# A change to a kernel

A Trainium2 kernel in raw Bass. Each change is traced through the code before it is run; then its result is given, and at the end why.

## The inputs

The reference program's inputs, by name, type and shape:

~~~text
x: float32 [4, 512, 128]
cond_1024: float32 [4, 128]
ctx_1024: float32 [4, 77, 128]
L0_xcond_attn1_wq: float32 [128, 1024]
L0_xcond_attn1_wk: float32 [128, 1024]
L0_xcond_attn1_wv: float32 [128, 1024]
L0_xcond_attn1_wo: float32 [1024, 128]
L0_xcond_attn1_bo: float32 [128]
L0_xcond_attn2_wq: float32 [128, 1024]
L0_xcond_attn2_wk: float32 [128, 1024]
L0_xcond_attn2_wv: float32 [128, 1024]
L0_xcond_attn2_wo: float32 [1024, 128]
L0_xcond_attn2_bo: float32 [128]
L0_xcond_ff_w1: float32 [128, 1024]
L0_xcond_ff_b1: float32 [1024]
L0_xcond_ff_w2: float32 [512, 128]
L0_xcond_ff_b2: float32 [128]
L0_xcond_norm1_w: float32 [128, 256]
L0_xcond_norm1_b: float32 [256]
L0_xcond_norm2_w: float32 [128, 256]
L0_xcond_norm2_b: float32 [256]
L0_xcond_norm3_w: float32 [128, 256]
L0_xcond_norm3_b: float32 [256]
L0_ffn_ln_g: float32 [128]
L0_ffn_ln_b: float32 [128]
L0_ffn_Wq: float32 [128, 1024]
L0_ffn_Wk: float32 [128, 1024]
L0_ffn_Wv: float32 [128, 1024]
L0_ffn_q_scale: float32 [16, 1, 64]
L0_ffn_k_scale: float32 [16, 1, 64]
L0_ffn_Wo: float32 [1024, 128]
L0_ffn_gate_w: float32 [128, 8]
L0_ffn_gate_b: float32 [8]
L0_ffn_w1: float32 [8, 128, 512]
L0_ffn_b1: float32 [8, 512]
L0_ffn_w2: float32 [8, 512, 128]
L0_ffn_b2: float32 [8, 128]
L1_xcond_W: float32 [128, 128]
L1_xcond_kernel: float32 [256, 384]
L1_xcond_recurrent_kernel: float32 [128, 384]
L1_xcond_bias: float32 [384]
L1_ffn_gate_w: float32 [8, 128]
L1_ffn_w1: float32 [8, 128, 512]
L1_ffn_w2: float32 [8, 512, 128]
~~~

## The kernel

This version passes the check below. Parts that the changes do not touch are left out, as marked.

~~~python
import math
from contextlib import ExitStack
import concourse.bass as bass
from concourse import mybir
F32 = mybir.dt.float32
BF16 = mybir.dt.bfloat16
U32 = mybir.dt.uint32
ALU = mybir.AluOpType
ACT = mybir.ActivationFunctionType
AX = mybir.AxisListType
P = 128
B = 4
S = 512
NT = S // P
CTX = 77
CPAD = 96
NP = 8
HD = 64
E = 8
FC = 4
TOPK = 2 * S // E
EPS, EPS_L2 = 1e-5, 1e-12
QK_SCALE = 10.0
BANK = 512
# ... lines 25 to 34 left out
        self.sem, self.base = sem, 0
def layer_norm(nc, ln, name, src, eps_sb, ident, rows_out=None, cols_out=None, scale=None, shift=None,
               add_to=None, gain_rows=None, bias_rows=None, per=NT):
    n_tiles = B * per
    with ExitStack() as ctx:
        def sb(n, shape):
            return ctx.enter_context(nc.sbuf_tensor(f"{name}_{n}", shape, F32))
# ... lines 42 to 44 left out
        tp = [ctx.enter_context(nc.psum_tensor(f"{name}_tp{b}", [P, S], F32)) for b in range(B)] if cols_out else None
        block = ctx.enter_context(nc.Block())
# ... lines 47 to 94 left out
def wait_positive(eng, sem, n):
    if not isinstance(n, int) or n > 0:
        eng.wait_ge(sem, n)
def turns(eng, turn):
    for pair in range(NP):
        turn(pair)
def attention(nc, spent, name, h_cols, y, wqkv, wo, ident, out_bias=None, masks=None, norm=None, q_scale=1.0, on_pool=None):
    causal = masks is not None
    U = 2 * NT
# ... lines 104 to 109 left out
    def tokens(b):
        return h_cols[:, b * S:(b + 1) * S]
    with ExitStack() as ctx:
        def sb(n, shape, dt=F32):
            return ctx.enter_context(nc.sbuf_tensor(f"{name}_{n}", shape, dt))
        def pb(n):
            return ctx.enter_context(nc.psum_tensor(f"{name}_{n}", [P, S], F32))
        def sem(n):
            return cleared(nc, spent, f"{name}_{n}")
        w_sb, wo_sb = sb("w_sb", [P, 3, P]), sb("wo_sb", [P, P])
        q_sb, k_sb, v_sb = sb("q_sb", [P, S]), sb("k_sb", [P, S]), sb("v_sb", [P, NT, P])
        probs, probs_t = sb("probs", [P, 4, S]), sb("probs_t", [P, 4, NT, P])
        o_sb = sb("o_sb", [P, S])
        negmax, total, rtotal = sb("negmax", [P, U]), sb("total", [P, U]), sb("rtotal", [P, U])
        sc = [pb(f"sc{i}") for i in range(4)]
        pt = [pb(f"pt{i}") for i in range(2)]
        ot, vb = pb("ot"), pb("vb")
        s_w, s_wo = sem("w"), sem("wo")
        s_pq, s_pk, s_pv = sem("pq"), sem("pk"), sem("pv")
        s_qe, s_ke, s_ve = sem("qe"), sem("ke"), sem("ve")
        s_sc, s_max, s_exp, s_rt, s_pn = sem("sc"), sem("max"), sem("exp"), sem("rt"), sem("pn")
        s_pt, s_pte, s_ot, s_oe, s_wd, s_y = sem("pt"), sem("pte"), sem("ot"), sem("oe"), sem("wd"), sem("y")
        s_y0 = sem("y0")
        if norm is not None:
            ones_half, qk_gain, eps_l2 = norm
            sq, rnorm = sb("sq", [P, 2, S]), sb("rnorm", [P, 2, S])
            s_sq, s_ss, s_ln, s_rn = sem("sq"), sem("ss"), sem("ln"), sem("rn")
        block = ctx.enter_context(nc.Block())
        if on_pool is not None:
            @block.gpsimd
            def _(pool):
                on_pool(pool)
# ... lines 142 to 150 left out
        def _(pe):
            def project_qk(it, pair, b):
                wait_positive(pe, s_w, pair * 16 + 16)
                wait_positive(pe, s_exp, it * U - 2)
                pe.matmul(sc[0][:], w_sb[:, 0, :], tokens(b), start=True, stop=True).then_inc(s_pq, 1)
                pe.matmul(sc[1][:], w_sb[:, 1, :], tokens(b), start=True, stop=True).then_inc(s_pk, 1)
            def project_v(it, b):
# ... lines 158 to 162 left out
            def square_sums(it):
                wait_positive(pe, s_exp, it * U)
                for i in range(2):
                    wait_positive(pe, s_sq, it * 2 + i + 1)
                    for j in range(2):
                        half = slice(HD * j, HD * j + HD)
                        last = pe.matmul(sc[2 + i][half, :], ones_half[half, half], sq[half, i, :], start=True, stop=True,
                                         tile_position=(HD * j, HD * j))
                    last.then_inc(s_ss, 1)
            def project_out(it, pair):
# ... lines 173 to 177 left out
            def scores(it, n):
# ... lines 179 to 193 left out
            def turn_probs(it, n):
# ... lines 195 to 201 left out
            def values(it, n):
# ... lines 203 to 251 left out
        def _(act):
            act.preload_act_table_set("natural_log_exp_and_others")
            def take_qk(it):
                if norm is None:
# ... lines 256 to 258 left out
                    act.activation(k_sb[:], sc[1][:], ACT.Copy).then_inc(s_ke, 1)
                else:
                    for i, projected in enumerate((s_pq, s_pk)):
                        wait_positive(act, projected, it + 1)
                        act.activation(sq[:, i, :], sc[i][:], ACT.Square).then_inc(s_sq, 1)
            def norms(it):
                for i in range(2):
                    wait_positive(act, s_ss, it * 2 + i + 1)
                    wait_positive(act, (s_qe, s_ke)[i], it)
                    act.activation(rnorm[:, i, :], sc[2 + i][:], ACT.Ln, bias=eps_l2[i],
                                   scale=(q_scale ** -2, 1.0)[i]).then_inc(s_ln, 1)
                    wait_positive(act, s_ln, it * 2 + i + 1)
                    act.activation(rnorm[:, i, :], rnorm[:, i, :], ACT.Exp, scale=-0.5).then_inc(s_rn, 1)
            def exponentials(it, u):
                wait_positive(act, s_max, it * U + u + 1)
                act.activation(probs[:, u % 4, 0:keys(u // 2)], sc[u % 4][:, 0:keys(u // 2)], ACT.Exp,
                               bias=negmax[:, u:u + 1], accum_out=total[:, u:u + 1]).then_inc(s_exp, 1)
            def take_turned(it, u):
                wait_positive(act, s_pt, it * U + u + 1)
                act.activation(probs_t[:, u % 4, 0:ktiles(u // 2), :],
                               pt[u % 2][:, 0:ktiles(u // 2) * P].rearrange("p (t q) -> p t q", q=P),
                               ACT.Copy).then_inc(s_pte, 1)
            def take_v(it):
                wait_positive(act, s_pv, it + 1)
                act.activation(v_sb[:], vb[:].rearrange("p (t d) -> p t d", d=P), ACT.Copy).then_inc(s_ve, 1)
            def turn(pair):
                for b in range(B):
                    it = pair * B + b
                    final = isinstance(pair, int) and it == NP * B - 1
                    if norm is not None:
                        take_v(it)
                    exponentials(it, 0)
                    exponentials(it, 1)
                    exponentials(it, 2)
                    if norm is None:
                        take_v(it)
                        exponentials(it, 3)
                        take_turned(it, 0)
                    else:
                        take_turned(it, 0)
                        exponentials(it, 3)
                    take_turned(it, 1)
                    exponentials(it, 4)
                    exponentials(it, 5)
                    take_turned(it, 2)
                    take_turned(it, 3)
                    exponentials(it, 6)
                    exponentials(it, 7)
                    take_turned(it, 4)
                    take_turned(it, 5)
                    if not final:
                        take_qk(it + 1)
                    take_turned(it, 6)
                    take_turned(it, 7)
                    if not final and norm is not None:
                        norms(it + 1)
            take_qk(0)
            if norm is not None:
                norms(0)
            turns(act, turn)
        @block.vector
        def _(dve):
            def maximum(it, u):
                wait_positive(dve, s_sc, it * U + u + 1)
                dve.tensor_reduce(negmax[:, u:u + 1], sc[u % 4][:, 0:keys(u // 2)], axis=AX.X, op=ALU.max,
                                  negate=True).then_inc(s_max, 1)
            def normalise(it, u):
                wait_positive(dve, s_exp, it * U + u + 1)
                dve.reciprocal(rtotal[:, u:u + 1], total[:, u:u + 1]).then_inc(s_rt, 1)
                wait_positive(dve, s_rt, it * U + u + 1)
                row = probs[:, u % 4, 0:keys(u // 2)]
                dve.tensor_scalar(row, row, rtotal[:, u:u + 1], None, ALU.mult).then_inc(s_pn, 1)
            def scale_qk(it, pair):
                for i, (to, done) in enumerate(((q_sb, s_qe), (k_sb, s_ke))):
                    wait_positive(dve, s_rn, it * 2 + i + 1)
                    dve.scalar_tensor_tensor(out=to[:], in0=sc[i][:], scalar=qk_gain[i][:, bass.ds(pair, 1)],
                                             in1=rnorm[:, i, :], op0=ALU.mult, op1=ALU.mult).then_inc(done, 1)
            def add_out(it, b):
                wait_positive(dve, s_wd, it + 1)
                wait_positive(dve, s_y, it + 1 - B)
                out = y[:, b * NT:(b + 1) * NT, :]
                dve.tensor_tensor(out, out, ot[:].rearrange("p (t d) -> p t d", d=P), ALU.add).then_inc(s_y, 1)
            def turn(pair):
                for b in range(B):
                    it = pair * B + b
                    first = isinstance(pair, int) and it == 0
                    final = isinstance(pair, int) and it == NP * B - 1
                    maximum(it, 0)
                    maximum(it, 1)
                    normalise(it, 0)
                    maximum(it, 2)
                    normalise(it, 1)
                    maximum(it, 3)
                    if not first:
                        add_out(it - 1, (b - 1) % B)
                    normalise(it, 2)
                    normalise(it, 3)
                    maximum(it, 4)
                    maximum(it, 5)
                    normalise(it, 4)
                    normalise(it, 5)
                    maximum(it, 6)
                    maximum(it, 7)
                    normalise(it, 6)
                    normalise(it, 7)
                    wait_positive(dve, s_ot, it + 1)
                    dve.tensor_copy(o_sb[:], ot[:]).then_inc(s_oe, 1)
                    if not final and norm is not None:
                        scale_qk(it + 1, pair if b + 1 < B else pair + 1)
            if out_bias is None:
                dve.memset(y[:], 0.0).then_inc(s_y0, 1)
                dve.wait_ge(s_y0, 1)
            else:
                dve.tensor_tensor(y[:], y[:], out_bias.rearrange("p (a d) -> p a d", a=1).broadcast_to([P, B * NT, P]),
                                  ALU.add).then_inc(s_y0, 1)
                dve.wait_ge(s_y0, 1)
            if norm is not None:
                scale_qk(0, 0)
# ... lines 377 to 387 stand in the diff
        def pb(n):
            return ctx.enter_context(nc.psum_tensor(f"{name}_{n}", [P, S], F32))
        def sem(n):
# ... lines 391 to 600 stand in the diff
        def sb(n, shape):
            return ctx.enter_context(nc.sbuf_tensor(f"ctab_{n}", shape, F32))
        def pb(n):
            return ctx.enter_context(nc.psum_tensor(f"ctab_{n}", [P, BANK], F32))
        def sem(n):
            return cleared(nc, spent, f"ctab_{n}")
        k_sb, v_sb = sb("k_sb", [P, 2, B, CTX]), sb("v_sb", [P, 2, B, CTX])
        pk, pv = pb("pk"), pb("pv")
        pa, po = [pb("pa0"), pb("pa1")], [pb("po0"), pb("po1")]
        s_k, s_v, s_kt, s_vt, s_a, s_o, s_at, s_ot = (sem(n) for n in ("k", "v", "kt", "vt", "a", "o", "at", "ot"))
        block = ctx.enter_context(nc.Block())
        context = ctx_cols.rearrange("p (b s) -> p b s", s=CPAD)[:, :, 0:CTX]
        n_out = B * CTX
        def by_key(bank):
            return bank[:, 0:n_out].rearrange("p (b s) -> p b s", s=CTX)
        @block.sync
        def _(sp):
            for h in range(H):
                sp.wait_ge(s_ot, h + 1)
                sp.dma_start(scratch[:, h * CTX:(h + 1) * CTX, :].rearrange("b k n -> k b n"), raw[:, :, h, :]).then_inc(s_raw, 16)
        @block.tensor
        def _(pe):
            def project(pair):
                wait_positive(pe, s_kt, pair)
                pe.wait_ge(s_w["wk"], 16)
                pe.matmul(by_key(pk), w_sb["wk"][:, pair, :], context, start=True, stop=True).then_inc(s_k, 1)
                wait_positive(pe, s_vt, pair)
                pe.wait_ge(s_w["wv"], 16)
                pe.matmul(by_key(pv), w_sb["wv"][:, pair, :], context, start=True, stop=True).then_inc(s_v, 1)
            project(0)
            for pair in range(NP):
                slot = pair % 2
                pe.wait_ge(s_kt, pair + 1)
                pe.wait_ge(s_w["wq"], 16)
                wait_positive(pe, s_at, 2 * pair)
                for j in range(2):
                    pe.matmul(pa[j][:, 0:n_out], w_sb["wq"][HD * j:HD * j + HD, pair, :],
                              k_sb[HD * j:HD * j + HD, slot, :, :].rearrange("p b s -> p (b s)"), start=True, stop=True).then_inc(s_a, 1)
                pe.wait_ge(s_vt, pair + 1)
                pe.wait_ge(s_w["wo"], 16)
                wait_positive(pe, s_ot, 2 * pair)
                for b in range(B):
                    for j in range(2):
                        last = pe.matmul(po[j][0:CTX, b * P:(b + 1) * P], v_sb[HD * j:HD * j + HD, slot, b, :],
                                         w_sb["wo"][HD * j:HD * j + HD, pair, :], start=True, stop=True)
                last.then_inc(s_o, 1)
                if pair + 1 < NP:
                    project(pair + 1)
        @block.scalar
        def _(act):
            for pair in range(NP):
                act.wait_ge(s_k, pair + 1)
                wait_positive(act, s_a, 2 * pair - 2)
                act.activation(k_sb[:, pair % 2, :, :], by_key(pk), ACT.Copy, scale=q_scale).then_inc(s_kt, 1)
                act.wait_ge(s_o, pair + 1)
                for j in range(2):
                    act.activation(raw[:, :, 2 * pair + j, :], po[j][0:CTX, :].rearrange("p (b n) -> p b n", n=P), ACT.Copy).then_inc(s_ot, 1)
        @block.vector
        def _(dve):
            dve.memset(outs[:, :, H * CTX // P, :], 0.0)
            for pair in range(NP):
                dve.wait_ge(s_v, pair + 1)
                wait_positive(dve, s_o, pair - 1)
                dve.tensor_copy(v_sb[:, pair % 2, :, :], by_key(pv)).then_inc(s_vt, 1)
                for j in range(2):
                    dve.wait_ge(s_a, 2 * pair + j + 1)
                    dve.tensor_copy(keys[:, :, 2 * pair + j, :], by_key(pa[j])).then_inc(s_at, 1)
def context_attention(nc, spent, name, h_cols, y, keys, outs, s_outs, ident, out_bias):
    H = 2 * NP
    NTT = B * NT
    HALF = H // 2 * CTX
    CHUNKS = -(-H * CTX // P)
    with ExitStack() as ctx:
        def sb(n, shape):
            return ctx.enter_context(nc.sbuf_tensor(f"{name}_{n}", shape, F32))
        def sem(n):
            return cleared(nc, spent, f"{name}_{n}")
        probs, probs_t = sb("probs", [P, 3, CHUNKS * P]), sb("probs_t", [P, 2, CHUNKS, P])
        top, total, rtotal = sb("top", [P, 2, H // 2]), sb("total", [P, 2, H // 2]), sb("rtotal", [P, 2, H // 2])
        shifted = sb("shifted", [P, 2, HALF])
        sc = [ctx.enter_context(nc.psum_tensor(f"{name}_sc{i}", [P, 2 * BANK], F32)) for i in range(2)]
        pt = [ctx.enter_context(nc.psum_tensor(f"{name}_pt{i}", [P, BANK], F32)) for i in range(3)]
        po = ctx.enter_context(nc.psum_tensor(f"{name}_po", [P, BANK], F32))
        s_sc, s_top, s_shift, s_exp, s_total, s_rt, s_pn, s_pt, s_pte, s_po, s_y, s_y0, s_pad = (
            sem(n) for n in ("sc", "top", "shift", "exp", "total", "rt", "pn", "pt", "pte", "po", "y", "y0", "pad"))
        block = ctx.enter_context(nc.Block())
        def scored(u):
            return sc[u % 2][:].rearrange("p (k w) -> p k w", w=BANK)[:, :, 0:4 * CTX].rearrange("p k (h s) -> p k h s", s=CTX)
# ... lines 689 to 692 left out
        def half_of(u):
            return probs[:, u // 2 % 3, u % 2 * HALF:(u % 2 + 1) * HALF]
        @block.tensor
        def _(pe):
            def scores(i):
                for half in range(2):
                    u = 2 * i + half
                    wait_positive(pe, s_shift, u - 1)
                    for k in range(2):
                        h = half * H // 2 + k * H // 4
                        last = pe.matmul(sc[u % 2][:, k * BANK:k * BANK + 4 * CTX], h_cols[:, i * P:(i + 1) * P],
                                         keys[:, i // NT, h:h + 4, :].rearrange("p h s -> p (h s)"), start=True, stop=True)
                    last.then_inc(s_sc, 1)
            def turn_probs(i):
                pe.wait_ge(s_pn, 2 * i + 2)
                for c in range(CHUNKS):
                    if c % 4 == 0:
                        wait_positive(pe, s_pte, 3 * (i - 1) + c // 4 + 1)
                    last = pe.transpose(pt[c // 4][:, c % 4 * P:(c % 4 + 1) * P], probs[:, i % 3, c * P:(c + 1) * P], ident)
                    if c % 4 == 3 or c == CHUNKS - 1:
                        last.then_inc(s_pt, 1)
            def project_out(i):
                pe.wait_ge(s_pte, 3 * i + 3)
                if i % NT == 0:
                    wait_positive(pe, s_y, i // NT)
# ... lines 718 to 748 left out
        def _(pool):
            pool.memset(probs[:, :, H * CTX:CHUNKS * P], 0.0).then_inc(s_pad, 1)
            for u in range(2 * NTT):
                pool.wait_ge(s_rt, u + 1)
                row = heads(half_of(u))
# ... lines 754 to 756 left out
        def _(dve):
# ... lines 758 to 768 left out
            def reciprocals(u):
                dve.wait_ge(s_total, u + 1)
                wait_positive(dve, s_pn, u - 1)
                dve.reciprocal(rtotal[:, u % 2, :], total[:, u % 2, :]).then_inc(s_rt, 1)
            def add_out(b):
                dve.wait_ge(s_po, b + 1)
                out = y[:, b * NT:(b + 1) * NT, :]
                dve.tensor_tensor(out, out, po[:].rearrange("p (t d) -> p t d", d=P), ALU.add).then_inc(s_y, 1)
# ... lines 777 to 790 left out
def feed_forward(nc, spent, h_cols, x, y, w1, b1, w2, b2_rows):
    with ExitStack() as ctx:
        def sb(n, shape):
            return ctx.enter_context(nc.sbuf_tensor(f"ff_{n}", shape, F32))
        def pb(n):
            return ctx.enter_context(nc.psum_tensor(f"ff_{n}", [P, S], F32))
        def sem(n):
            return cleared(nc, spent, f"ff_{n}")
# ... lines 799 to 801 left out
        s_w, s_up, s_gelu, s_hid, s_down, s_y, s_y0 = (sem(n) for n in ("w", "up", "gelu", "hid", "down", "y", "y0"))
        block = ctx.enter_context(nc.Block())
        @block.sync
        def _(sp):
            sp.dma_start(w1_sb[:], w1).then_inc(s_w, 16)
            sp.dma_start(b1_sb[:], b1).then_inc(s_w, 16)
            sp.dma_start(w2_sb[:], w2).then_inc(s_w, 16)
# ... lines 809 to 856 left out
def first_experts(nc, spent, name, h_cols, acc, gates, w1, b1, w2):
    RING = 3
    with ExitStack() as ctx:
        def pb(n):
            return ctx.enter_context(nc.psum_tensor(f"{name}_{n}", [P, S], F32))
        def sb(n, *shape):
            return ctx.enter_context(nc.sbuf_tensor(f"{name}_{n}", [P, *shape], F32))
        def sem(n):
            return cleared(nc, spent, f"{name}_{n}")
        w1_sb, w2_sb, b1_sb, hidden = sb("w1", RING, FC * P), sb("w2", RING, FC, P), sb("b1", E, FC), sb("hidden", 2, FC, S)
        up, down = [pb("up0"), pb("up1")], [pb("down0"), pb("down1")]
        s_w, s_b1 = [sem(f"w{i}") for i in range(RING)], sem("b1")
        s_up, s_gelu, s_down, s_acc = sem("up"), sem("gelu"), sem("down"), sem("acc")
        block = ctx.enter_context(nc.Block())
        tokens = h_cols.rearrange("p (b s) -> p b s", s=S)[:, :, 0:P]
        @block.sync
        def _(sp):
            sp.dma_start(b1_sb[:], b1.rearrange("e p n -> p e n")).then_inc(s_b1, 16)
            for e in range(E):
                wait_positive(sp, s_down, e - RING + 1)
                sp.dma_start(w1_sb[:, e % RING, :], w1[e]).then_inc(s_w[e % RING], 16)
                sp.dma_start(w2_sb[:, e % RING, :, :], w2[e]).then_inc(s_w[e % RING], 16)
# ... lines 879 to 917 left out
def best_experts(nc, name, h_cols, h_rows, acc, gw, ident, numbers, scratch, w1, w2):
    NTT, UNITS, RING = B * NT, E * B, 8
    with ExitStack() as ctx:
        def sb(n, shape, dt=F32):
            return ctx.enter_context(nc.sbuf_tensor(f"{name}_{n}", shape, dt))
        def pb(n):
            return ctx.enter_context(nc.psum_tensor(f"{name}_{n}", [P, S], F32))
        def sem(n):
            return ctx.enter_context(nc.semaphore(f"{name}_{n}"))
        logits, shifted, expd, probs = (sb(n, [P, NTT, E]) for n in ("logits", "shifted", "expd", "probs"))
        top, total, rtotal = (sb(n, [P, NTT]) for n in ("top", "total", "rtotal"))
# ... lines 929 to 934 left out
        fetched, tokens = sb("fetched", [P, RING, P]), sb("tokens", [P, 2, TOPK])
# ... lines 936 to 938 left out
        s_w, s_fetch = [sem(f"w{k}") for k in range(2)], [sem(f"fetch{k}") for k in range(RING)]
# ... lines 940 to 943 left out
        block = ctx.enter_context(nc.Block())
# ... lines 945 to 1089 left out
def gating(nc, name, h_cols, gates, gw, gb_rows, ident, acc, b2, per=NT):
    NTT = B * per
    with ExitStack() as ctx:
        def sb(n, shape):
            return ctx.enter_context(nc.sbuf_tensor(f"{name}_{n}", shape, F32))
        def pb(n):
            return ctx.enter_context(nc.psum_tensor(f"{name}_{n}", [P, S], F32))
        def sem(n):
            return ctx.enter_context(nc.semaphore(f"{name}_{n}"))
        logits, shifted = sb("logits", [P, NTT, E]), sb("shifted", [P, NTT, E])
        expd = sb("expd", [P, NTT, E])
        top, total, rtotal = sb("top", [P, NTT]), sb("total", [P, NTT]), sb("rtotal", [P, NTT])
        lg = pb("lg")
        tp = [pb(f"tp{i}") for i in range(4)]
        s_lg, s_step, s_exp, s_g, s_tp, s_ev, s_mm = (sem(n) for n in ("lg", "step", "exp", "g", "tp", "ev", "mm"))
        g3 = gates[:, 0:NTT * E].rearrange("p (t e) -> p t e", e=E)
        gates_t = sb("gates_t", [E, NTT * P])
        block = ctx.enter_context(nc.Block())
# ... lines 1108 to 1122 left out
        def _(act):
            act.wait_ge(s_step, 3)
            act.activation(expd[:], shifted[:], ACT.Exp).then_inc(s_exp, 1)
        @block.vector
        def _(dve):
# ... lines 1128 to 1135 left out
            if gb_rows is not None:
                bias = gb_rows.rearrange("p (a e) -> p a e", a=1).broadcast_to([P, NTT, E])
# ... lines 1138 to 1155 left out
def recurrence_tables(nc, name, ctx_t, ctx_k, w_t, k_ctx, bias_rows, is_key, score_w, gate_w):
    with ExitStack() as ctx:
        s_mm = ctx.enter_context(nc.semaphore(f"{name}_mm"))
        ps = [ctx.enter_context(nc.psum_tensor(f"{name}_ps{i}", [P, BANK], F32)) for i in range(4)]
        block = ctx.enter_context(nc.Block())
        @block.tensor
        def _(pe):
            pe.matmul(ps[0][:, 0:B * CPAD], w_t, ctx_t, start=True, stop=True).then_inc(s_mm, 1)
            for k in range(3):
                pe.matmul(ps[1 + k][:, 0:3 * P], ctx_k[:, k * P:(k + 1) * P], k_ctx, start=True, stop=True)\
                  .then_inc(s_mm, 1)
# ... lines 1167 to 1174 left out
def recurrence(nc, x_t, score_w, gate_w, h_w, x_w, mask_l, mask_r, spread, h0_t, later):
    with ExitStack() as ctx:
        def sb(n, w, dt=F32):
            return ctx.enter_context(nc.sbuf_tensor(f"gru_{n}", [P, w], dt))
        def pb(n):
            return ctx.enter_context(nc.psum_tensor(f"gru_{n}", [P, BANK], F32))
        def sem(n):
            return ctx.enter_context(nc.semaphore(f"gru_{n}"))
# ... lines 1183 to 1188 left out
        negmax, total, rtotal = sb("negmax", 1), sb("total", 2), sb("rtotal", 1)
# ... lines 1190 to 1200 left out
        h_cols, x, y, g_rows, b_rows, gain, bias, ident = (later[n] for n in (
            "h_cols", "x", "y", "g_rows", "b_rows", "gain", "bias", "ident"))
        w1, b1, w2, wqkv, wo, kc, vc, masks, qk_gain, gw, gb_rows, b2 = (later[n] for n in (
            "w1", "b1", "w2", "wqkv", "wo", "kc", "vc", "masks", "qk_gain", "gate_w", "gate_b_rows", "b2"))
        bk_in, bk_pair, bk_turn, bk_out = pb("bg_in"), [pb("bg_pair0"), pb("bg_pair1")], pb("bg_turn"), pb("bg_out")
        RING = 3
        w1_sb, w2_sb, b1_sb = tile("w1", RING, FC * P), tile("w2", RING, FC, P), tile("b1", E, FC)
        u, sq, hid = tile("u", 3, S), tile("sq", 2, S), tile("hid", 2, S)
        half_gates = tile("half_gates", B * NT * E)
        s_w = [late_sem(f"w{i}") for i in range(RING)]
# ... lines 1211 to 1220 left out
        s_lg, s_gstep, s_gexp, s_gate, s_gt, s_gte, s_b2, s_y = (
            late_sem(n) for n in ("lg", "gstep", "gexp", "gate", "gt", "gte", "b2", "y"))
        wa_sb, wo_sb = tile("wa", 2, 3, P), tile("wo", 2, P)
        qk_sq, ss, rn, rows = tile("qk_sq", 4, HD), tile("ss", 4), tile("rn", 4), tile("rows", 2 * P)
        q_sb, k_own, v_own = tile("q", P), tile("k_own", P), tile("v_own", 3, P)
        probs, o_sb = tile("probs", 2, S), tile("o", P)
        amax, asum, arsum, q_gain10, inverse = tile("amax", 2), tile("asum", 2), tile("arsum", 2), tile("q_gain10", NP), tile("inverse", 1)
        s_wa = [late_sem(f"wa{i}") for i in range(2)]
        (s_pj, s_asq, s_ss, s_av, s_rn, s_rows, s_qkt, s_aq, s_asc, s_amax, s_aexp, s_art, s_apn, s_apt, s_apte, s_val, s_oe, s_awo, s_add) = (
            late_sem(n) for n in ("pj", "asq", "ss", "av", "rn", "rows", "qkt", "aq", "asc", "amax", "aexp", "art", "apn", "apt", "apte",
                                  "val", "oe", "awo", "add"))
        block = ctx.enter_context(nc.Block())
        n_init = 16
        history = x_t
        C, U = E * FC, NP * B
        PACE = {1: 2, 2: 2, 3: 3}
# ... lines 1237 to 1242 left out
        STAGES = {2: {"project": 0, "squares": 1, "scales": 1, "rows": 2, "turn": 2, "scores": 3, "max0": 4, "exp0": 4, "max1": 5, "exp1": 5,
# ... lines 1244 to 1248 left out
        tokens = h_cols.rearrange("p (b s) -> p b s", s=S)
# ... lines 1250 to 1395 left out
            def project_out(g, n, m):
                pe.wait_ge(s_oe, m + 1)
                pe.matmul(bk_out[:, P:2 * P], o_sb[:], wo_sb[:, m // B % 2, :], start=True, stop=True).then_inc(s_awo, 1)
# ... lines 1399 to 1527 left out
            def normalise(at, norm, j):
                act.wait_ge(s_rstd, 4 * at + 4)
                act.activation(xn[:, j, :], source(norm)[:, j, :], ACT.Identity, bias=nshift[:, j:j + 1],
                               scale=rstd[:, j:j + 1]).then_inc(s_norm, 1)
# ... lines 1532 to 1553 left out
            def take_v(g, n, m):
                pair, b = divmod(n, B)
                if g == 3:
                    wait_positive(act, s_val, m - 2)
                act.activation(v_own[:, m % 3, :] if g == 3 else vc[:, pair, b, g, :], bk_in[:, 2 * P:3 * P], ACT.Copy).then_inc(s_av, 1)
# ... lines 1559 to 1565 left out
            def exponentials(g, n, m, j):
                act.wait_ge(s_amax, 2 * m + j + 1)
                wait_positive(act, s_apt, 2 * (m - 1) + j + 1)
                act.activation(probs[:, j, 0:(g + 1) * P], bk_pair[j][:, 0:(g + 1) * P], ACT.Exp, bias=amax[:, j:j + 1],
                               accum_out=asum[:, j:j + 1]).then_inc(s_aexp, 1)
# ... lines 1571 to 1576 left out
            def take_out(g, n, m):
                act.wait_ge(s_val, m + 1)
                wait_positive(act, s_awo, m)
                act.activation(o_sb[:], bk_out[:, 0:P], ACT.Copy).then_inc(s_oe, 1)
# ... lines 1581 to 1777 left out
            def maximum(g, n, m, j):
                dve.wait_ge(s_asc, 2 * m + j + 1)
                wait_positive(dve, s_aexp, 2 * (m - 1) + j + 1)
                dve.tensor_reduce(amax[:, j:j + 1], bk_pair[j][:, 0:(g + 1) * P], axis=AX.X, op=ALU.max, negate=True).then_inc(s_amax, 1)
# ... lines 1782 to 1892 left out
def add_history(nc, x, history, ident):
    with ExitStack() as ctx:
        s_tp = ctx.enter_context(nc.semaphore("hist_tp"))
        tp = [ctx.enter_context(nc.psum_tensor(f"hist_tp{b}", [P, S], F32)) for b in range(B)]
        block = ctx.enter_context(nc.Block())
        by_batch = history.rearrange("p (t b) -> p b t", b=B)
        @block.tensor
        def _(pe):
            for b in range(B):
                for j in range(NT):
                    last = pe.transpose(tp[b][:, j * P:(j + 1) * P], by_batch[:, b, j * P:(j + 1) * P], ident)
                last.then_inc(s_tp, 1)
        @block.vector
        def _(dve):
            for b in range(B):
                dve.wait_ge(s_tp, b + 1)
                rows = x[:, b * NT:(b + 1) * NT, :]
                dve.tensor_tensor(rows, rows, tp[b][:].rearrange("p (t d) -> p t d", d=P), ALU.add)
def condition_columns(nc, cond_t, norm_w, norm_b, columns):
    with ExitStack() as ctx:
        s_mm = ctx.enter_context(nc.semaphore("cond_mm"))
        ps = ctx.enter_context(nc.psum_tensor("cond_ps", [P, S], F32))
        block = ctx.enter_context(nc.Block())
        @block.tensor
        def _(pe):
            for i in range(6):
                last = pe.matmul(ps[:, i * B:(i + 1) * B], norm_w[:, i * P:(i + 1) * P], cond_t, start=True, stop=True)
            last.then_inc(s_mm, 1)
        @block.vector
        def _(dve):
            dve.wait_ge(s_mm, 1)
            for i in range(6):
                dve.tensor_scalar(columns[:, i * B:(i + 1) * B], ps[:, i * B:(i + 1) * B], norm_b[:, i:i + 1],
                                  1.0 if i % 2 == 0 else 0.0, ALU.add, ALU.add)
def program(nc, a, out):
    with ExitStack() as ctx:
        def sb(n, shape, dt=F32):
            return ctx.enter_context(nc.sbuf_tensor(n, shape, dt))
        ln = {n: Counted(ctx.enter_context(nc.semaphore(f"ln_{n}")))
              for n in ("stats", "aggr", "sqrt", "rstd", "xn", "turned", "gained", "biased")}
# ... lines 1933 to 1947 left out
        narrow = {n: sb(f"b_{n}", [c[n].shape[0], c[n].shape[1]], BF16) for n in ("masks", "mask_l", "mask_r")}
# ... lines 1949 to 1972 left out
        ident, eps = c["ident"], c["eps"][:, 0:1]
# ... lines 1974 to 1980 left out
        gain, bias = (lambda b: c["ln_cols"][:, 0:1]), (lambda b: c["ln_cols"][:, 1:2])
# ... lines 1982 to 1985 left out
            def _(dve):
                dve.wait_ge(s_late, 16 * (1 + len(short)))
                for n, t in narrow.items():
                    dve.tensor_copy(t[:], c[n])
        c.update({n: t[:] for n, t in narrow.items()})
        masks = (c["masks"][:, 0:P], c["masks"][:, P:2 * P])
        context_tables(nc, spent, c["ctx_t"], cross_w, s_cross_w, raw, s_raw, cross_keys, cross_outs, scratch, HD ** -0.5)
        condition_columns(nc, c["cond_t"], c["norm_w"], c["norm_b"], columns)
        scale, shift = columns_of(0)
# ... lines 1995 to 2004 left out
        scale, shift = columns_of(1)
# ... lines 2006 to 2008 left out
        scale, shift = columns_of(2)
# ... lines 2010 to 2018 left out
            vc = own.enter_context(nc.sbuf_tensor("values", [P, NP, B, 3, P], F32))
# ... lines 2020 to 2050 left out
            def _(sp):
                sp.dma_start(out.rearrange("(n p) d -> p n d", p=P), x[:]).then_inc(s_out, 16)
                sp.wait_ge(s_out, 16)
# ... lines 2054 to 2099 left out
    group, row = np.arange(P) // 32, np.arange(P) % 32
# ... lines 2101 to 2124 left out
~~~

## The check

Each version is built for the chip and then run in the instruction-level simulator with its race detector on. The run must end, and the outputs must be finite and agree with the reference within bounds. A version can fail by a data race, a semaphore race, a deadlock, NaN or inf, wrong values, a read of memory that it has not written, or a refusal by the build. The simulator fills memory that was never written with NaN and refuses most reads of bytes that still belong to an earlier tile.

## Change 1, to the kernel above

~~~diff
--- before.py
+++ after.py
@@ -377,11 +377,11 @@
             turns(dve, turn)
             add_out(NP * B - 1, B - 1)
 def first_causal(nc, spent, name, h_cols, y, wqkv, wo, ident, masks, norm, q_scale, kc, vc):
-    U = 2 * B
-    LAST = NP - 1
     tokens = h_cols.rearrange("p (b s) -> p b s", s=S)[:, :, 0:P]
     def place(n):
         return slice(n * P, (n + 1) * P)
+    def per_batch(bank):
+        return bank[:].rearrange("p (b s) -> p b s", b=B)
     with ExitStack() as ctx:
         def sb(n, shape, dt=F32):
             return ctx.enter_context(nc.sbuf_tensor(f"{name}_{n}", shape, dt))
@@ -391,210 +391,207 @@
             return cleared(nc, spent, f"{name}_{n}")
         w_sb, wo_sb = sb("w_sb", [P, 3, P]), sb("wo_sb", [P, P])
         q_sb = sb("q_sb", [P, S])
-        probs, probs_t = sb("probs", [P, 4, P]), sb("probs_t", [P, 4, P])
+        probs, probs_t = sb("probs", [P, 2, B, P]), sb("probs_t", [P, 2, S])
         o_sb = sb("o_sb", [P, S])
-        negmax, total, rtotal = sb("negmax", [P, U]), sb("total", [P, U]), sb("rtotal", [P, U])
-        sc = [pb(f"sc{i}") for i in range(4)]
-        pt = [pb(f"pt{i}") for i in range(2)]
-        ot, vb = pb("ot"), pb("vb")
-        s_w, s_wo = sem("w"), sem("wo")
-        s_pq, s_pk, s_pv = sem("pq"), sem("pk"), sem("pv")
-        s_qe, s_ke, s_ve = sem("qe"), sem("ke"), sem("ve")
-        s_sc, s_max, s_exp, s_rt, s_pn = sem("sc"), sem("max"), sem("exp"), sem("rt"), sem("pn")
-        s_pt, s_pte, s_ot, s_oe, s_wd, s_y = sem("pt"), sem("pte"), sem("ot"), sem("oe"), sem("wd"), sem("y")
-        s_y0 = sem("y0")
+        negmax, total, rtotal = sb("negmax", [P, 2 * B]), sb("total", [P, 2 * B]), sb("rtotal", [P, 2 * B])
+        qk, sc = [pb(f"qk{i}") for i in range(2)], [pb(f"sc{j}") for j in range(2)]
+        ss, vb, pt, ot = pb("ss"), pb("vb"), pb("pt"), pb("ot")
         ones_half, qk_gain, eps_l2 = norm
         sq, rnorm = sb("sq", [P, 2, S]), sb("rnorm", [P, 2, S])
-        s_sq, s_ss, s_ln, s_rn = sem("sq"), sem("ss"), sem("ln"), sem("rn")
+        s_w, s_wo, s_pq, s_pv, s_sq, s_ss, s_ln, s_rn, s_qe, s_ke, s_ve = (
+            sem(n) for n in ("w", "wo", "pq", "pv", "sq", "ss", "ln", "rn", "qe", "ke", "ve"))
+        s_sc, s_max, s_exp, s_rt, s_pn, s_pt, s_pte = (sem(n) for n in ("sc", "max", "exp", "rt", "pn", "pt", "pte"))
+        s_ot, s_oe, s_wd, s_y = (sem(n) for n in ("ot", "oe", "wd", "y"))
         block = ctx.enter_context(nc.Block())
         @block.sync
         def _(sp):
-            for pair in range(NP):
-                wait_positive(sp, s_pv, pair)
-                sp.dma_start(w_sb[:], wqkv[pair]).then_inc(s_w, 16)
-                wait_positive(sp, s_wd, pair)
-                sp.dma_start(wo_sb[:], wo[pair]).then_inc(s_wo, 16)
+            sp.dma_start(w_sb[:], wqkv[0]).then_inc(s_w, 16)
+            for it in range(NP):
+                if it + 1 < NP:
+                    sp.wait_ge(s_pv, it + 1)
+                    sp.dma_start(w_sb[:], wqkv[it + 1]).then_inc(s_w, 16)
+                wait_positive(sp, s_wd, it)
+                sp.dma_start(wo_sb[:], wo[it]).then_inc(s_wo, 16)
         @block.tensor
         def _(pe):
             def project_qk(it):
-                wait_positive(pe, s_w, it * 16 + 16)
-                wait_positive(pe, s_exp, it * U - 2)
-                pe.matmul(sc[0][:], w_sb[:, 0, :], tokens, start=True, stop=True).then_inc(s_pq, 1)
-                pe.matmul(sc[1][:], w_sb[:, 1, :], tokens, start=True, stop=True).then_inc(s_pk, 1)
+                pe.wait_ge(s_w, it * 16 + 16)
+                wait_positive(pe, s_ke, it)
+                for i in range(2):
+                    pe.matmul(qk[i][:], w_sb[:, i, :], tokens, start=True, stop=True).then_inc(s_pq, 1)
             def project_v(it):
                 wait_positive(pe, s_ve, it)
-                for kt in range(4):
-                    last = pe.matmul(vb[:, kt * P:(kt + 1) * P], tokens[:, kt, :], w_sb[:, 2, :],
-                                     start=True, stop=True)
+                for b in range(B):
+                    last = pe.matmul(vb[:, place(b)], tokens[:, b, :], w_sb[:, 2, :], start=True, stop=True)
                 last.then_inc(s_pv, 1)
-            def square_sums(it):
-                wait_positive(pe, s_exp, it * U)
-                for i in range(2):
-                    wait_positive(pe, s_sq, it * 2 + i + 1)
+            def square_sums(it, i):
+                pe.wait_ge(s_sq, it * 2 + i + 1)
+                wait_positive(pe, s_ln, it * 2 + i)
+                for j in range(2):
+                    half = slice(HD * j, HD * j + HD)
+                    last = pe.matmul(ss[half, :], ones_half[half, half], sq[half, i, :], start=True, stop=True,
+                                     tile_position=(HD * j, HD * j))
+                last.then_inc(s_ss, 1)
+            def scores(it, j):
+                pe.wait_ge(s_qe, it + 1)
+                pe.wait_ge(s_ke, it + 1)
+                wait_positive(pe, s_exp, (it - 1) * 2 * B + (j + 1) * B)
+                half = slice(HD * j, HD * j + HD)
+                for b in range(B):
+                    pe.matmul(sc[j][:, place(b)], q_sb[half, place(b)], kc[half, it, b, 0:P], start=b == 0, stop=False, skip_group_check=True)
+                for b in range(B):
+                    last = pe.matmul(sc[j][:, place(b)], masks[0], masks[1], start=False, stop=True, skip_group_check=True)
+                last.then_inc(s_sc, 1)
+            def turn_probs(it, j):
+                pe.wait_ge(s_pn, it * 2 + j + 1)
+                wait_positive(pe, s_pte, it * 2 + j)
+                for b in range(B):
+                    last = pe.transpose(pt[:, place(b)], probs[:, j, b, :], ident)
+                last.then_inc(s_pt, 1)
+            def values(it):
+                pe.wait_ge(s_pte, it * 2 + 2)
+                pe.wait_ge(s_ve, it + 1)
+                wait_positive(pe, s_y, it)
+                for b in range(B):
                     for j in range(2):
                         half = slice(HD * j, HD * j + HD)
-                        last = pe.matmul(sc[2 + i][half, :], ones_half[half, half], sq[half, i, :], start=True, stop=True,
-                                         tile_position=(HD * j, HD * j))
-                    last.then_inc(s_ss, 1)
+                        last = pe.matmul(ot[half, place(b)], vc[:, it, b, 0, half], probs_t[:, j, place(b)], start=True, stop=True,
+                                         tile_position=(0, HD * j))
+                last.then_inc(s_ot, 1)
             def project_out(it):
-                wait_positive(pe, s_oe, it + 1)
-                wait_positive(pe, s_wo, it * 16 + 16)
-                for j in range(4):
-                    last = pe.matmul(ot[:, j * P:(j + 1) * P], o_sb[:, j * P:(j + 1) * P], wo_sb[:], start=True, stop=True)
+                pe.wait_ge(s_oe, it + 1)
+                pe.wait_ge(s_wo, it * 16 + 16)
+                for b in range(B):
+                    last = pe.matmul(ot[:, place(b)], o_sb[:, place(b)], wo_sb[:], start=True, stop=True)
                 last.then_inc(s_wd, 1)
-            def scores(it, n):
-                for j in range(2):
-                    u = 2 * n + j
-                    if u == 0:
-                        wait_positive(pe, s_qe, it + 1)
-                        wait_positive(pe, s_ke, it + 1)
-                    else:
-                        wait_positive(pe, s_exp, it * U + u - 3)
-                    half = slice(HD * j, HD * j + HD)
-                    pe.matmul(sc[u % 4][:, 0:P], q_sb[half, place(n)], kc[half, it, n, 0:P], start=True, stop=False)
-                for j in range(2):
-                    pe.matmul(sc[(2 * n + j) % 4][:, 0:P], masks[0], masks[1], start=False, stop=True).then_inc(s_sc, 1)
-            def turn_probs(it, n):
-                for j in range(2):
-                    u = 2 * n + j
-                    wait_positive(pe, s_pn, it * U + u + 1)
-                    wait_positive(pe, s_pte, it * U + u - 1)
-                    pe.transpose(pt[j][:, 0:P], probs[:, u % 4, :], ident).then_inc(s_pt, 1)
-            def values(it, n):
-                wait_positive(pe, s_pte, it * U + 2 * n + 2)
-                if n == 0:
-                    wait_positive(pe, s_ve, it + 1)
-                    wait_positive(pe, s_y, it)
-                for j in range(2):
-                    half = slice(HD * j, HD * j + HD)
-                    last = pe.matmul(ot[half, place(n)], vc[:, it, n, 0, half], probs_t[:, (2 * n + j) % 4, :], start=True, stop=True,
-                                     tile_position=(0, HD * j))
-                if n == 3:
-                    last.then_inc(s_ot, 1)
             project_qk(0)
-            square_sums(0)
-            for it in range(LAST + 1):
-                project_v(it)
-                if it:
+            project_v(0)
+            square_sums(0, 0)
+            square_sums(0, 1)
+            for it in range(NP + 1):
+                more, rest = it + 1 < NP, it > 0
+                if it < NP:
+                    scores(it, 0)
+                if more:
+                    project_qk(it + 1)
+                if it < NP:
+                    scores(it, 1)
+                if more:
+                    project_v(it + 1)
+                if rest:
+                    turn_probs(it - 1, 1)
+                if more:
+                    square_sums(it + 1, 0)
+                if rest:
+                    values(it - 1)
+                if more:
+                    square_sums(it + 1, 1)
+                if rest:
                     project_out(it - 1)
-                scores(it, 0)
-                scores(it, 1)
-                turn_probs(it, 0)
-                scores(it, 2)
-                values(it, 0)
-                turn_probs(it, 1)
-                scores(it, 3)
-                values(it, 1)
-                turn_probs(it, 2)
-                if it < LAST:
-                    project_qk(it + 1)
-                turn_probs(it, 3)
-                if it < LAST:
-                    square_sums(it + 1)
-                values(it, 2)
-                values(it, 3)
-            project_out(LAST)
+                if it < NP:
+                    turn_probs(it, 0)
         @block.scalar
         def _(act):
             act.preload_act_table_set("natural_log_exp_and_others")
-            def take_qk(it):
-                for i, projected in enumerate((s_pq, s_pk)):
-                    wait_positive(act, projected, it + 1)
-                    act.activation(sq[:, i, :], sc[i][:], ACT.Square).then_inc(s_sq, 1)
+            def squares(it):
+                for i in range(2):
+                    act.wait_ge(s_pq, it * 2 + i + 1)
+                    wait_positive(act, s_ss, (it - 1) * 2 + i + 1)
+                    act.activation(sq[:, i, :], qk[i][:], ACT.Square).then_inc(s_sq, 1)
             def norms(it):
                 for i in range(2):
-                    wait_positive(act, s_ss, it * 2 + i + 1)
+                    act.wait_ge(s_ss, it * 2 + i + 1)
                     wait_positive(act, (s_qe, s_ke)[i], it)
-                    act.activation(rnorm[:, i, :], sc[2 + i][:], ACT.Ln, bias=eps_l2[i],
-                                   scale=(q_scale ** -2, 1.0)[i]).then_inc(s_ln, 1)
-                    wait_positive(act, s_ln, it * 2 + i + 1)
+                    act.activation(rnorm[:, i, :], ss[:], ACT.Ln, bias=eps_l2[i], scale=(q_scale ** -2, 1.0)[i]).then_inc(s_ln, 1)
+                    act.wait_ge(s_ln, it * 2 + i + 1)
                     act.activation(rnorm[:, i, :], rnorm[:, i, :], ACT.Exp, scale=-0.5).then_inc(s_rn, 1)
-            def exponentials(it, u):
-                wait_positive(act, s_max, it * U + u + 1)
-                act.activation(probs[:, u % 4, :], sc[u % 4][:, 0:P], ACT.Exp,
-                               bias=negmax[:, u:u + 1], accum_out=total[:, u:u + 1]).then_inc(s_exp, 1)
-            def take_turned(it, u):
-                wait_positive(act, s_pt, it * U + u + 1)
-                act.activation(probs_t[:, u % 4, :], pt[u % 2][:, 0:P], ACT.Copy).then_inc(s_pte, 1)
-            def take_v(it):
-                wait_positive(act, s_pv, it + 1)
-                act.activation(vc[:, it, :, 0, :], vb[:].rearrange("p (b d) -> p b d", d=P), ACT.Copy).then_inc(s_ve, 1)
-            take_qk(0)
+            def exponentials(it, j):
+                act.wait_ge(s_max, it * 2 + j + 1)
+                wait_positive(act, s_pt, (it - 1) * 2 + j + 1)
+                wait_positive(act, s_rt, (it - 1) * 2 + j + 1)
+                for b in range(B):
+                    u = j * B + b
+                    act.activation(probs[:, j, b, :], sc[j][:, place(b)], ACT.Exp, bias=negmax[:, u:u + 1],
+                                   accum_out=total[:, u:u + 1]).then_inc(s_exp, 1)
+            squares(0)
             norms(0)
-            for it in range(LAST + 1):
-                take_v(it)
+            for it in range(NP):
                 exponentials(it, 0)
+                if it + 1 < NP:
+                    squares(it + 1)
+                    norms(it + 1)
                 exponentials(it, 1)
-                exponentials(it, 2)
-                take_turned(it, 0)
-                exponentials(it, 3)
-                take_turned(it, 1)
-                exponentials(it, 4)
-                exponentials(it, 5)
-                take_turned(it, 2)
-                take_turned(it, 3)
-                exponentials(it, 6)
-                exponentials(it, 7)
-                take_turned(it, 4)
-                take_turned(it, 5)
-                if it < LAST:
-                    take_qk(it + 1)
-                take_turned(it, 6)
-                take_turned(it, 7)
-                if it < LAST:
-                    norms(it + 1)
+        @block.gpsimd
+        def _(pool):
+            for it in range(NP):
+                for j in range(2):
+                    pool.wait_ge(s_rt, it * 2 + j + 1)
+                    pool.tensor_tensor(probs[:, j, :, :], probs[:, j, :, :],
+                                       rtotal[:, j * B:(j + 1) * B].rearrange("p (b a) -> p b a", a=1).broadcast_to([P, B, P]), ALU.mult)\
+                        .then_inc(s_pn, 1)
         @block.vector
         def _(dve):
-            def maximum(it, u):
-                wait_positive(dve, s_sc, it * U + u + 1)
-                dve.tensor_reduce(negmax[:, u:u + 1], sc[u % 4][:, 0:P], axis=AX.X, op=ALU.max,
-                                  negate=True).then_inc(s_max, 1)
-            def normalise(it, u):
-                wait_positive(dve, s_exp, it * U + u + 1)
-                dve.reciprocal(rtotal[:, u:u + 1], total[:, u:u + 1]).then_inc(s_rt, 1)
-                wait_positive(dve, s_rt, it * U + u + 1)
-                row = probs[:, u % 4, :]
-                dve.tensor_scalar(row, row, rtotal[:, u:u + 1], None, ALU.mult).then_inc(s_pn, 1)
-            def scale_qk(it):
-                wait_positive(dve, s_rn, it * 2 + 1)
-                dve.scalar_tensor_tensor(out=q_sb[:], in0=sc[0][:], scalar=qk_gain[0][:, it:it + 1], in1=rnorm[:, 0, :],
+            def maximum(it, j):
+                dve.wait_ge(s_sc, it * 2 + j + 1)
+                wait_positive(dve, s_exp, (it - 1) * 2 * B + (j + 1) * B)
+                dve.tensor_reduce(negmax[:, j * B:(j + 1) * B], per_batch(sc[j]), axis=AX.X, op=ALU.max, negate=True).then_inc(s_max, 1)
+            def reciprocals(it, j):
+                dve.wait_ge(s_exp, it * 2 * B + (j + 1) * B)
+                wait_positive(dve, s_pn, (it - 1) * 2 + j + 1)
+                dve.reciprocal(rtotal[:, j * B:(j + 1) * B], total[:, j * B:(j + 1) * B]).then_inc(s_rt, 1)
+            def take_turned(it, j):
+                dve.wait_ge(s_pt, it * 2 + j + 1)
+                wait_positive(dve, s_ot, it)
+                dve.tensor_copy(probs_t[:, j, :], pt[:]).then_inc(s_pte, 1)
+            def take_v(it):
+                dve.wait_ge(s_pv, it + 1)
+                dve.tensor_copy(vc[:, it, :, 0, :], per_batch(vb)).then_inc(s_ve, 1)
+            def take_out(it):
+                dve.wait_ge(s_ot, it + 1)
+                wait_positive(dve, s_wd, it)
+                dve.tensor_copy(o_sb[:], ot[:]).then_inc(s_oe, 1)
+            def add_out(it):
+                dve.wait_ge(s_wd, it + 1)
+                out = y[:].rearrange("p (b t) d -> p b t d", t=NT)[:, :, 0, :]
+                if it == 0:
+                    dve.tensor_copy(out, per_batch(ot)).then_inc(s_y, 1)
+                else:
+                    dve.wait_ge(s_y, it)
+                    dve.tensor_tensor(out, out, per_batch(ot), ALU.add).then_inc(s_y, 1)
+            def scale_q(it):
+                dve.wait_ge(s_rn, it * 2 + 1)
+                wait_positive(dve, s_sc, it * 2)
+                dve.scalar_tensor_tensor(out=q_sb[:], in0=qk[0][:], scalar=qk_gain[0][:, it:it + 1], in1=rnorm[:, 0, :],
                                          op0=ALU.mult, op1=ALU.mult).then_inc(s_qe, 1)
-                wait_positive(dve, s_rn, it * 2 + 2)
-                dve.scalar_tensor_tensor(out=kc[:, it, :, 0:P], in0=sc[1][:].rearrange("p (b s) -> p b s", b=B),
-                                         scalar=qk_gain[1][:, it:it + 1], in1=rnorm[:, 1, :].rearrange("p (b s) -> p b s", b=B),
-                                         op0=ALU.mult, op1=ALU.mult).then_inc(s_ke, 1)
-            def add_out(it):
-                wait_positive(dve, s_wd, it + 1)
-                wait_positive(dve, s_y, it)
-                out = y[:].rearrange("p (b t) d -> p b t d", t=NT)[:, :, 0, :]
-                dve.tensor_tensor(out, out, ot[:].rearrange("p (b d) -> p b d", d=P), ALU.add).then_inc(s_y, 1)
-            dve.memset(y[:], 0.0).then_inc(s_y0, 1)
-            dve.wait_ge(s_y0, 1)
-            scale_qk(0)
-            for it in range(LAST + 1):
-                maximum(it, 0)
-                maximum(it, 1)
-                normalise(it, 0)
-                maximum(it, 2)
-                normalise(it, 1)
-                maximum(it, 3)
-                if it:
+            def scale_k(it):
+                dve.wait_ge(s_rn, it * 2 + 2)
+                dve.scalar_tensor_tensor(out=kc[:, it, :, 0:P], in0=per_batch(qk[1]), scalar=qk_gain[1][:, it:it + 1],
+                                         in1=rnorm[:, 1, :].rearrange("p (b s) -> p b s", b=B), op0=ALU.mult, op1=ALU.mult).then_inc(s_ke, 1)
+            take_v(0)
+            scale_q(0)
+            scale_k(0)
+            for it in range(NP + 1):
+                more, rest = it + 1 < NP, it > 0
+                if it < NP:
+                    maximum(it, 0)
+                if rest:
+                    reciprocals(it - 1, 1)
+                if it < NP:
+                    maximum(it, 1)
+                if more:
+                    take_v(it + 1)
+                if it < NP:
+                    reciprocals(it, 0)
+                if rest:
+                    take_turned(it - 1, 1)
+                    take_out(it - 1)
+                if more:
+                    scale_q(it + 1)
+                    scale_k(it + 1)
+                if rest:
                     add_out(it - 1)
-                normalise(it, 2)
-                normalise(it, 3)
-                maximum(it, 4)
-                maximum(it, 5)
-                normalise(it, 4)
-                normalise(it, 5)
-                maximum(it, 6)
-                maximum(it, 7)
-                normalise(it, 6)
-                normalise(it, 7)
-                wait_positive(dve, s_ot, it + 1)
-                dve.tensor_copy(o_sb[:], ot[:]).then_inc(s_oe, 1)
-                if it < LAST:
-                    scale_qk(it + 1)
-            add_out(LAST)
+                if it < NP:
+                    take_turned(it, 0)
 def context_tables(nc, spent, ctx_cols, w_sb, s_w, raw, s_raw, keys, outs, scratch, q_scale):
     H = 2 * NP
     with ExitStack() as ctx:
~~~

### Trace

1. The hunks, in order.
- Names: `U`, `LAST` go; `per_batch(bank)` views a bank as [P, 4, 128].
- Buffers: `probs` [P,4,P] becomes [P,2,B,P], and `probs_t` becomes [P,2,S]. Banks become `qk`×2, `sc`×2, `ss`, `vb`, `pt`, `ot`. `s_pk` and `s_y0` go.
- SP: `w_sb` is fetched one trip ahead.
- PE: scores for four batches in one bank per head half; most other stages skewed by one trip.
- ACT: only squares, norms and exponentials remain.
- Pool: new in-place multiply of `probs` by `rtotal`.
- DVE: takes the copies of `pt`, `vb` and `ot`; the memset of `y` goes, and `add_out(0)` copies.

2. Space and legality. The PSUM banks number 2+2+1+1+1+1 = 8, each [P,512] fp32 = 2 KiB, so all eight fit exactly. SBUF grows by 2 KiB for `probs` and 2 KiB for `probs_t` per partition; the total cannot be formed. Semaphores fall from 24 to 22. Pool touches only `probs` and `rtotal`, both SBUF. Every DVE instruction with two tensor inputs has at most one from PSUM (`qk[i]` with `rnorm`, `ot` with `y`).

3. Is the accumulation in `scores` right with four groups in a bank? `start=b == 0` clears the written bits of the bank over all four quadrants, since the output has 128 partitions. For b=1..3, `start=False` meets clear bits in columns 128b..128b+127 and overwrites. The mask matmuls then meet set bits and add. The Trainium skill's PSUM page gives exactly this idiom: `first_mm` only on the first matmul, disjoint columns. A start flag on every b with masks afterwards would have failed; this form holds.

4. Other packed banks. `values` and `project_v` use `start=True, stop=True` on every matmul with no later addition, so cleared bits lose nothing. `square_sums` writes partitions 0-63 and 64-127 of `ss` from row tiles 0 and 64: different quadrants of the bank. The transposes into `pt` never accumulate.

5. SP by hand. Trip 0 loads w[0], then waits `s_pv`≥1 and loads w[1]; `project_v(0)` is the last reader of w[0] and matmuls complete in order. Then wo[0]. Trip 3: `s_pv`≥4, w[4], `s_wd`≥3, wo[3]. `project_qk(4)` waits `s_w`≥80 = five loads. Each next load follows a PE instruction that had waited for the previous one, so no two DMAs share an open semaphore count. Trip 7 only loads wo[7] after `s_wd`≥7.

6. Can `qk` be overwritten early? `project_qk(it+1)` waits `s_ke`≥it+1, the later of the two DVE reads; `scores(it,0)` before it on PE waits `s_qe`≥it+1 too. ACT's squares of `qk` precede through `s_sq`, `s_ss`, `s_ln`, `s_rn`. Closed.

7. One `ss` bank for two sums. `square_sums(it,1)` waits `s_ln`≥2it+1, so the Ln of sum 0 has read it. `square_sums(it+1,0)` waits `s_ln`≥2it+2. `sq` slot i is rewritten after `s_ss`≥2(it-1)+i+1, and `rnorm` slot i after `s_qe` or `s_ke`≥it. Closed.

8. `sc`, `negmax`, `total`, `probs`. Exponentials add 4 per call in the order (0,0),(0,1),(1,0)..., so call (it,j) ends at 8it+4(j+1). `scores(1,0)` waits 4, `scores(1,1)` 8, `maximum(1,0)` 4, `reciprocals(0,0)` 4, `reciprocals(0,1)` 8: all agree. `exponentials(it,j)` waits `s_pt` and `s_rt`≥2(it-1)+j+1, freeing `probs` half j and the `total` columns. `reciprocals` waits `s_pn` before rewriting `rtotal`. Pool reads `probs` after `s_rt`, which follows `s_exp`. Pool cores each keep to their own partitions, and neighbouring calls touch different halves.

9. `pt`, `probs_t`, `ot`, `o_sb`. `turn_probs(it,j)` waits `s_pte`≥2it+j: all earlier turns copied out. `take_turned(it,j)` waits `s_ot`≥it, so values(it-1) has read `probs_t`. `values(it)` waits `s_y`≥it, `project_out` waits `s_oe`, `take_out` waits `s_wd`≥it. `q_sb` is rewritten after `s_sc`≥2it. Each holds; `add_out` also waits its own `s_y` before reading `y` back.

10. Is there a cycle in a middle trip, it=3? PE: scores(3,0) after `s_ke`=4; project_qk(4); scores(3,1) needs exp 24, already given; project_v(4) needs `s_ve`≥4, given by DVE in trip 2. turn_probs(2,1) needs `s_pn`≥6, from reciprocals(2,1), which DVE issues right after maximum(3,0). square_sums(4,0) needs squares(4), which ACT runs after exponentials(3,0). values(2) needs `s_pte`≥6.
DVE: maximum(3,1), take_v(4) (`s_pv`≥5), reciprocals(3,0) (exp 28), take_turned(2,1) (`s_pt`≥6), take_out(2) (`s_ot`≥3), scale_q(4) (`s_rn`≥9), scale_k(4), add_out(2), take_turned(3,0).
ACT's norms(4) wait for square_sums(4,1), which PE places after values(2) and which needs `s_ln`≥9 only. project_out(2) then needs `s_oe`≥3, already issued ahead of scale_q. turn_probs(3,0) needs `s_pn`≥7, from reciprocals(3,0). No edge points backward.

11. First and last trips. Trip 0: DVE takes `vb` before scale_q(0); project_v(0) stands before the square sums on PE, so no loop. Trip 8: PE runs turn_probs(7,1), values(7), project_out(7); DVE runs reciprocals(7,1), take_turned(7,1), take_out(7), add_out(7). Pool's sixteenth multiply feeds `s_pn`=16, which turn_probs(7,1) awaits. All finish.

12. Does anything miss `dve.memset(y[:], 0.0)`? Old code zeroed all B·NT row tiles. New `add_out(0)` writes only t=0 of each batch by `tensor_copy(out, per_batch(ot))`, which covers every element that trips 1..7 add to. Tiles t=1..3 are left with whatever `y` held. The later user is the background work in `recurrence`, which takes `y` from `later` and has `s_add` and `s_y`; whether its first write to tiles 1..3 copies or adds lies in lines left out, as do the calls around `first_causal`. It cannot be settled from the printed code; the printed reads of `y` within this function concern t=0 only. It stays the main open risk: stale finite values or NaN if those tiles are accumulated into.

13. Weighing. The riskiest new access in sight is the shared score bank; `start=b == 0` closes it, and `wait_positive(pe, s_exp, (it - 1) * 2 * B + (j + 1) * B)` closes its reuse. No race, cycle or illegal operand follows from the printed lines. The residual doubt is the dropped zeroing of tiles 1..3 of `y`, plus 4 KiB of SBUF. The forecast is that it passes.

Verdict before the run: it passes the check (chance of passing: 70 in 100).

### Result

The version passed the check. It also gave the right result on a Trainium2 chip.

## Why change 1 passed

A near version deadlocked:

~~~text
DeadlockException: Deadlock detected!
simulate(): machine quiescent with 17 timeline(s) still parked — deadlock:
  core 0 I-9039: parked on SemWait { wait: SyncWait { sync_type: semaphore, id: 132, ant_name: Some("causal_wd"), wait_mode: sem_ge_imm, wait_value: Some(1), wait_reg: None }, receive_overhead_ns: 0 }
  core 0 I-9134: parked on SemWait { wait: SyncWait { sync_type: semaphore, id: 111, ant_name: Some("causal_w"), wait_mode: sem_ge_imm, wait_value: Some(48), wait_reg: None }, receive_overhead_ns: 12 }
[cut]
~~~

From that version to this one:

~~~diff
--- before.py
+++ after.py
@@ -406,7 +406,9 @@
         @block.sync
         def _(sp):
+            sp.dma_start(w_sb[:], wqkv[0]).then_inc(s_w, 16)
             for it in range(NP):
-                wait_positive(sp, s_pv, it)
-                sp.dma_start(w_sb[:], wqkv[it]).then_inc(s_w, 16)
+                if it + 1 < NP:
+                    sp.wait_ge(s_pv, it + 1)
+                    sp.dma_start(w_sb[:], wqkv[it + 1]).then_inc(s_w, 16)
                 wait_positive(sp, s_wd, it)
                 sp.dma_start(wo_sb[:], wo[it]).then_inc(s_wo, 16)
~~~

The weight fetches could most easily have broken it. PE runs one trip ahead: in trip `it` it issues `project_qk(it + 1)` before `project_out(it - 1)`, and only the latter raises `s_wd`.

In the near version SP handles `wqkv[it]`, then `wait_positive(sp, s_wd, it)`, in one trip. At SP trip 1 it waits `s_wd`≥1 with `wqkv[2]` not yet issued. PE in trip 1 is at `project_qk(2)`, whose `pe.wait_ge(s_w, it * 16 + 16)` asks for 48, the third load. `project_out(0)`, which would raise `s_wd` to 1, stands behind it on PE. The message shows both ends: I-9039 parked on `causal_wd` at 1, I-9134 on `causal_w` at 48.

This version loads `wqkv[0]` first and issues `wqkv[it + 1]` before waiting `s_wd`≥`it`. In SP trip 1, `sp.wait_ge(s_pv, it + 1)` asks for 2, met by `project_v(1)` in PE trip 0. So `wqkv[2]` leaves before the wait for `s_wd`≥1.

The rule comes from the code and the message: a queue executes its waits in order, so a load that a producer needs may not stand behind a wait for that producer's later instruction.

The trace in hindsight. The forecast was right. Step 13 rested it on the shared score bank, but the deciding lines are in step 5: it wrote SP's order, "`s_pv`≥4, w[4], `s_wd`≥3, wo[3]", and 80 for `project_qk(4)`. It used them for overwriting and shared counts, not for a cycle. Step 10, the cycle search, lists "project_qk(4)" without its `s_w` wait, so the real risk was only half closed.

Step 10 is false in "needs `s_ln`≥9 only": `square_sums(4,1)` also waits `s_sq`≥10. Its "exp 24, already given" is also not forced: `exponentials(2, 1)` is issued after `norms(3)` and may still be running; it depends on nothing behind that wait, so no cycle follows.

Step 12 rested on left-out lines. The result settles that dropping the zeroing of `y` does no harm in this check or in the chip run, and that the SBUF growth fits.

To carry over. When a change skews an engine's stages by a trip, recheck the DMA queue that feeds it: each load must be issued before any wait on that queue for an instruction the engine places after the load's consumer.
